# Four conditional layers with shared and top-two routed expert MLPs

A Trainium2 kernel in raw Bass, and a series of changes to it. Each change is traced through the code, then its result is given.

Eight batches of 128 columns pass through two conditional linear layers, a shared expert with top-two routed experts, and a gated third layer chosen by the first routed expert. The sync queue loads expert weights into rotating homes, the scalar engine rounds weights and evaluates activations, Pool forms the remainders left by that rounding, the tensor engine multiplies, and the vector engine routes, gates and adds. For batches 1 to 6 each routed gate and up weight is used as a rounded part in the four-slot ring `wide_h` plus a remainder. Every engine runs its own program in order, and counted semaphores such as `u_done`, `hid_ready`, `down_done`, `wide_high` and `out_done` order the engines and the reuse of each buffer.

## The inputs

The reference program's inputs, by name, type and shape:

~~~text
x: float32 [8, 128, 128]
cond_8: float32 [8, 8]
L0_cond_W_base: float32 [128, 128]
L0_cond_b_base: float32 [128]
L0_cond_As: float32 [8, 16, 128]
L0_cond_Bs: float32 [8, 128, 16]
L1_cond_weight: float32 [8, 128, 128]
L1_cond_mask: float32 [128, 128]
L1_cond_bias: float32 [128]
L2_cond_skill_gate: float32 [8, 128, 512]
L2_cond_skill_up: float32 [8, 128, 512]
L2_cond_skill_down: float32 [8, 512, 128]
L2_cond_shared_gate: float32 [128, 512]
L2_cond_shared_up: float32 [128, 512]
L2_cond_shared_down: float32 [512, 128]
L3_cond_W_up: float32 [8, 256, 128]
L3_cond_b_up: float32 [8, 256]
L3_cond_W_gate: float32 [8, 256, 128]
L3_cond_b_gate: float32 [8, 256]
L3_cond_W_down: float32 [8, 128, 256]
L3_cond_b_down: float32 [8, 128]
~~~

## The kernel

This version passes the check below. Parts that the changes do not touch are left out, as marked.

~~~python
import concourse.bass as bass
from concourse import mybir
from contextlib import ExitStack
B, S, C = 8, 128, 128
E = 8
R = 16
I = 512
H = 256
T = I // 128
HC = H // 128
OL = E * C // 128
OH = C // OL
HALF = B // 2
N = HALF * S
Q = N // 2
TOP_K = 2
SCALING = 32.0 / R
STOP_SCALE = 1.0 / 12
NSH = 2 * T
LOWEST = -3.0e38
QUAD = 32
PAIRS, THIRD = 7, 3
RING = 4
IN_BANK = 4
TURNED = range(1, B - 1)
HEAD = 2 * C + B + B * E
_WIDTHS = [C, C, 1, 1, (2 * HC + 1) * E]
REST_PARTS = [(sum(_WIDTHS[:n]), width) for n, width in enumerate(_WIDTHS)]
REST = sum(_WIDTHS)
WARM = 6
def build(nc, x, head, rest_in, shared, skill, layer3, out):
    fp32, fp32r, i32 = mybir.dt.float32, mybir.dt.float32r, mybir.dt.int32
    ALU, ACT, AX = mybir.AluOpType, mybir.ActivationFunctionType, mybir.AxisListType
    ctx = ExitStack()
    with ctx:
        ctx.enter_context(nc.allow_non_contiguous_dma(reason="columns of biases"))
        def sb(name, shape, dt=fp32):
            return ctx.enter_context(nc.sbuf_tensor(name, shape, dt))
        def sem(name):
            return ctx.enter_context(nc.semaphore(name))
        def both(rounded, plain, shape):
            with nc.sbuf_tensor(rounded, shape, fp32r) as first:
                pass
            return first, sb(plain, shape)
# ... lines 45 to 51 left out
        rank = sb("rank", [128, TOP_K, B])
        hot1 = sb("hot1", [128, B, E])
        rest = sb("rest", [128, B, E])
        chosen = sb("chosen", [128, B * TOP_K], i32)
# ... lines 56 to 72 left out
        base_t, mask_t, b0col, b1col, bias3 = (rest_sb[:, at:at + n] for at, n in REST_PARTS)
        bias_t = bias3.rearrange("p (n e) -> p n e", e=E)
        base_i = sb("base_i", [128, C])
        zeros = nc.const_aps.tensor(0.0, [128, 128], fp32)
# ... lines 77 to 100 left out
        w3_homes = [w3[:, n, :, :] for n in range(THIRD)] + [late_w3[:, 3 * n:3 * (n + 1), :] for n in range(2)]
        bias_hot = sb("bias_hot", [128, 2 * HC + 1, B, E])
        bsel = sb("bsel", [128, 2 * HC + 1, B])
        half_bias = sb("half_bias", [128, HC, B])
        x3_t = sb("x3_t", [C, 4, S])
# ... lines 106 to 111 left out
        bank = [ctx.enter_context(nc.psum_tensor(f"bank{n}", [128, 512], fp32)) for n in range(8)]
        g_ps, u_ps = bank[0:2], bank[2:4]
        shg_ps = [bank[0], bank[1], bank[6]]
        def shu_ps(k):
            return bank[7] if k == 2 else (bank[2], bank[3], bank[4])[k % 3]
        def tanh3(b):
            return bank[7][:, HC * S:2 * HC * S].rearrange("p (c s) -> p c s", c=HC) if b < IN_BANK else x3b[:, :, :]
# ... lines 119 to 151 left out
        def columns(b):
            return bass.DynSlice(b * S, S)
        def at_least(v, n):
            return not isinstance(v, int) or v >= n
        def is_last(b):
            return isinstance(b, int) and b == B - 1
        def out_bank(b):
            return bank[0] if is_last(b) else bank[6]
        def up3_ps(b, c):
            return (bank[3], bank[2])[c] if is_last(b) else bank[7]
        def gate3_ps(b, c):
            return (bank[1], bank[4])[c] if is_last(b) else bank[5]
        def fills(b, q):
            return (b - q) // 2 + 1
        def acc_ps(b):
            return bank[0] if is_last(b) else bank[4]
        def pair_of(b, k):
            p = TOP_K * b + k
            return homes[p % len(homes)], pair_in[p % len(homes)], p // len(homes) + 1
        def low_of(b, k):
            return lows[(TOP_K * b + k) % len(homes)]
        def third_of(b):
            return w3_homes[b % len(w3_homes)], w3_in[b % len(w3_homes)], b // len(w3_homes) + 1
        def ring_at(b, k):
            return TOP_K * (b - TURNED[0]) + k
        def down_at(b, k):
            return NSH + TOP_K * b + k + 1
        def swaps(b):
            return len([a for a in TURNED if a <= b and a % 2 == b % 2])
        def stores_landed(sp):
            for q in range(2):
                sp.wait_ge(stored[q], 16 * (B // 2))
        with nc.Block() as block:
            @block.sync
            def _(sp):
# ... lines 187 to 190 left out
                def expert(b, k):
                    return sp.value_load(chosen[0:1, bass.DynSlice(TOP_K * b + k, 1)], min_val=0, max_val=E - 1)
                def load_pair(b, k, e):
                    w, landed, _ = pair_of(b, k)
                    part = 1 if b in TURNED else 0
                    sp.dma_start(w, skill[bass.DynSlice(e, 1), :, part:part + 3, :].rearrange("o p n i -> (o p) n i")).then_inc(landed, 16)
                def swap(b):
                    q = b % 2
                    sp.wait_ge(turned_ready, TOP_K * (b - TURNED[0] + 1))
                    if b - 2 in TURNED:
                        sp.wait_ge(down_done, down_at(b - 2, 1))
                    for a in range(T):
                        sp.dma_start(hid_t[q][:, a, :, :], turned[q][QUAD * a:QUAD * (a + 1), :, :, :]).then_inc(swapped[q], 16)
                def load_w3(b, e, used=None):
                    if used is not None:
                        sp.wait_ge(out_done, used)
                    w, landed, _ = third_of(b)
                    sp.dma_start(w, layer3[bass.DynSlice(e, 1), :, :, :].rearrange("o p n h -> (o p) n h")).then_inc(landed, 16)
                def store(b, q):
                    sp.wait_ge(out_ready, b + 1)
                    sp.dma_start(out[bass.DynSlice(b, 1), :, :].rearrange("o c s -> (o c) s"),
                                 out_sb[:, q, :]).then_inc(stored[q], 16)
                picked = {}
                def pick(b, k):
                    picked[b, k] = expert(b, k)
                def load(b, k):
                    load_pair(b, k, picked[b, k])
                pick(0, 0)
                load(0, 0)
                pick(0, 1)
                load(0, 1)
                pick(1, 0)
                load(1, 0)
                load_w3(0, picked[0, 0])
                for b, k in ((1, 1), (2, 0), (2, 1), (3, 0)):
                    pick(b, k)
                    load(b, k)
                pick(3, 1)
                sp.wait_ge(sh_low, 3)
                load(3, 1)
                load_w3(1, picked[1, 0])
                load_w3(2, picked[2, 0])
                for b in range(4, B):
                    pick(b, 0)
                    pick(b, 1)
                sp.wait_ge(down_done, NSH)
                load(4, 0)
                load(4, 1)
                load(5, 0)
                swap(1)
                sp.wait_ge(down_done, down_at(0, 0))
                load(5, 1)
                sp.wait_ge(down_done, down_at(0, 1))
                load(6, 0)
                swap(2)
                load_w3(3, picked[3, 0])
                store(0, 0)
                swap(3)
                sp.wait_ge(down_done, down_at(1, 0))
                load(6, 1)
                load_w3(4, picked[4, 0])
                sp.wait_ge(down_done, down_at(1, 1))
                load(7, 0)
                swap(4)
                sp.wait_ge(down_done, down_at(2, 0))
                load(7, 1)
                load_w3(5, picked[5, 0], 1)
                swap(5)
                load_w3(6, picked[6, 0], 2)
                store(1, 1)
                swap(6)
                load_w3(7, picked[7, 0], 3)
                for b in range(2, B - 2):
                    store(b, b % 2)
                store(B - 2, 0)
                store(B - 1, 1)
            @block.gpsimd
            def _(pool):
                pool.memset(ident[:, :], 0.0).then_inc(pool_step, 1)
                pool.wait_ge(pool_step, 1)
                pool.affine_select(out=ident[:, :], in_=ident[:, :], compare_op=ALU.not_equal, fill=1.0, base=0,
                                   pattern=[[-1, 128]], channel_multiplier=1).then_inc(consts, 1)
                pool.iota(rev[:, :], [[-1, E]], base=E, channel_multiplier=0,
                          allow_small_or_imprecise_dtypes=True).then_inc(consts, 1)
                pool.wait_ge(consts, 1)
                pool.wait_ge(rest_landed, 16)
                pool.wait_ge(b_mixed, HALF)
                pool.tensor_tensor(base_i[:, :], base_t, ident[:, :], ALU.add).then_inc(base_ready, 1)
                def shared_low_part(n):
                    pool.wait_ge(sh_high, n + 1)
                    pool.tensor_tensor(shared_l[:, n, :], shared_sb[:, n, :], shared_h[:, n, :].bitcast(fp32),
                                       ALU.subtract).then_inc(sh_low, 1)
                pool.wait_ge(val2_ready, 1)
                shared_low_part(0)
                shared_low_part(1)
                pool.wait_ge(ranked, 1)
                pool.tensor_scalar(chosen[:, :].rearrange("p (b k) -> p k b", k=TOP_K), rank[:, :, :], -1.0, float(E),
                                   ALU.mult, ALU.add).then_inc(routed, 1)
                pool.wait_ge(x2_low, 1)
                shared_low_part(2)
                def wide_low_part(b, k, m):
                    w, _, _ = pair_of(b, k)
                    pool.wait_ge(wide_high, 2 * ring_at(b, k) + m + 1)
                    pool.tensor_tensor(low_of(b, k)[:, m, :], w[:, m, :], wide_h[:, ring_at(b, k) % RING, m, :].bitcast(fp32),
                                       ALU.subtract).then_inc(wide_low, 1)
                def hidden_low_part(k):
                    pool.wait_ge(hid_high, k + 1)
                    pool.tensor_tensor(hid_l[:, k % 3, :], hid[:, k % 2, :], hid_h[:, k % 3, :].bitcast(fp32),
                                       ALU.subtract).then_inc(hid_low, 1)
# ... lines 300 to 314 left out
            def _(act):
# ... lines 316 to 321 left out
                def round_shared(n):
                    act.wait_ge(gate_up_in if n < 2 else shared_down_in, 16)
                    act.activation(shared_h[:, n, :], shared_sb[:, n, :], ACT.Copy).then_inc(sh_high, 1)
                def stream1(n):
                    act.wait_ge(x1_done, n + 1)
                    act.activation(x1_t[:, Q * n:Q * (n + 1)], x1_ps[n][:, 0:Q], ACT.Identity, bias=b0col).then_inc(x1_ready, 1)
# ... lines 328 to 333 left out
                act.wait_ge(shifted_ready, 2)
                act.activation(expo_all[:, :], shifted_all[:, :], ACT.Exp).then_inc(expo_ready, 1)
                act.preload_act_table(ACT.Gelu_apprx_tanh)
                def gelu_step(k, n, ps):
                    act.wait_ge(g_done, k + 1)
                    if at_least(k, 2):
                        act.wait_ge(hid_ready, k - 1)
                    act.activation(gelu[:, n, :], ps[:, :], ACT.Gelu_apprx_tanh).then_inc(gelu_ready, 1)
                def halve3(b):
                    act.wait_ge(bias_ready, 1)
                    act.wait_ge(up3_done, HC * (b + 1))
                    if at_least(b, 1):
                        act.wait_ge(gate3_ready, HC * b)
                        act.wait_ge(tanh3_ready, b)
                    for c in range(HC):
                        act.activation(half3[:, c, :], up3_ps(b, c)[:, S * c:S * (c + 1)], ACT.Identity,
                                       bias=half_bias[:, c, b:b + 1], scale=0.5).then_inc(half3_ready, 1)
                def tanh_step(b):
                    act.wait_ge(half3_ready, HC * (b + 1))
                    if at_least(b, 1):
                        act.wait_ge(hid3_ready, HC * b)
                    act.activation(tanh3(b), half3[:, :, :], ACT.Tanh).then_inc(tanh3_ready, 1)
                def silu_step(b, q):
                    for c in range(HC):
                        act.wait_ge(up3_done, HC * b + c + 1)
                        act.activation(silu3[:, q, c, :], up3_ps(b, c)[:, S * c:S * (c + 1)], ACT.Silu,
                                       bias=bsel[:, c, b:b + 1]).then_inc(silu3_ready, 1)
                def add_bias3(b, q):
                    act.wait_ge(x3_ready, b + 1)
                    act.activation(x3b[:, q, :], x3_t[:, b % 4, :], ACT.Identity, bias=bsel[:, 2 * HC, b:b + 1]).then_inc(x3b_ready, 1)
                def round_part(b, k, m):
                    w, landed, fill = pair_of(b, k)
                    if m == 0:
                        act.wait_ge(landed, 16 * fill)
                        if ring_at(b, k) >= RING:
                            act.wait_ge(u_done, NSH + TOP_K * (b - 2) + k + 1)
                    act.activation(wide_h[:, ring_at(b, k) % RING, m, :], w[:, m, :], ACT.Copy).then_inc(wide_high, 1)
                def round_pair(b, k):
                    for m in range(2):
                        round_part(b, k, m)
                def round_batch(b):
                    for k in range(TOP_K):
                        round_pair(b, k)
                def gelus(b):
                    for k in range(TOP_K):
                        gelu_step(NSH + TOP_K * b + k, k, g_ps[k])
                def round_hidden(k):
                    act.wait_ge(hid_ready, k + 1)
                    if k >= 3:
                        act.wait_ge(down_done, k - 2)
                    act.activation(hid_h[:, k % 3, :], hid[:, k % 2, :], ACT.Copy).then_inc(hid_high, 1)
                gelu_step(0, 0, shg_ps[0])
                for k in range(1, NSH):
                    gelu_step(k, k % 2, shg_ps[k % 3])
                    round_hidden(k - 1)
                    if k >= 4:
                        round_part(1, (k - 4) // 2, (k - 4) % 2)
                round_hidden(NSH - 1)
                gelus(0)
                round_batch(2)
                gelus(1)
                round_batch(3)
                halve3(0)
                tanh_step(0)
                gelus(2)
                round_batch(4)
                gelus(3)
                round_batch(5)
                gelus(4)
                round_pair(6, 0)
                halve3(1)
                tanh_step(1)
                for b in range(5, B):
                    gelus(b)
                    if b == 5:
                        round_pair(6, 1)
                    halve3(b - 3)
                    tanh_step(b - 3)
                halve3(B - 3)
                tanh_step(B - 3)
                act.preload_act_table(ACT.Silu)
                silu_step(B - 2, 0)
                silu_step(B - 1, 1)
                add_bias3(B - 2, 0)
                add_bias3(B - 1, 1)
            @block.vector
            def _(dve):
                steps = [0]
                def then(ins):
                    steps[0] += 1
                    ins.then_inc(dve_step, 1)
                    dve.wait_ge(dve_step, steps[0])
                def over_e(a):
                    return a.unsqueeze(2).broadcast_to([128, B, E])
                def over_b(a):
                    return a.unsqueeze(1).broadcast_to([128, B, a.shape[1]])
                cond3 = condb.rearrange("p (b e) -> p b e", e=E)
                dve.wait_ge(consts, 2)
                steps[0] += 1
                dve.reduce_sum(delta[:, :], ident[:, :].rearrange("p (e o) -> p o e", o=OH), axis=AX.X).then_inc(dve_step, 1)
                dve.wait_ge(head_in, 16)
                for b in range(HALF):
                    dve.tensor_scalar(b_mix[:, b, :], b_sb, wcol[:, b:b + 1], None, ALU.mult).then_inc(b_mixed, 1)
                dve.wait_ge(dve_step, steps[0])
                dve.tensor_tensor(mix1[:, :].rearrange("p (b o) -> p b o", o=OH), delta[:, :].unsqueeze(1).broadcast_to([128, B, OH]),
                                  wcol.unsqueeze(2).broadcast_to([128, B, OH]), ALU.mult).then_inc(mix1_ready, 1)
                then(dve.reduce_max(m1[:, :], cond3, axis=AX.X))
                dve.tensor_tensor(shifted, cond3, over_e(m1[:, :]), ALU.subtract).then_inc(shifted_ready, 1)
                def weights0(h):
                    dve.wait_ge(p0_done, h + 1)
                    if h == 0:
                        dve.wait_ge(base_ready, 1)
                    dve.scalar_tensor_tensor(p0[:, HALF * h:HALF * (h + 1), :], bank[3 + h][:, :].rearrange("c (b o) -> c b o", o=C),
                                             SCALING, base_i[:, :].unsqueeze(1).broadcast_to([C, HALF, C]),
                                             ALU.mult, ALU.add).then_inc(p0_ready, 1)
                def weights1(h):
                    dve.wait_ge(p1_done, h + 1)
                    if h == 0:
                        dve.wait_ge(rest_landed, 16)
                    ols = slice(h * (OL // 2), (h + 1) * (OL // 2))
                    dve.tensor_tensor(
                        p1[:, :, :].rearrange("t b (ol oh) -> t ol b oh", oh=OH)[:, ols, :, :],
                        bank[5 + h][:, :].rearrange("t (ol b oh) -> t ol b oh", b=B, oh=OH),
                        mask_t.rearrange("t (ol oh) -> t ol oh", oh=OH)[:, ols, :].unsqueeze(2)
                        .broadcast_to([128, OL // 2, B, OH]), ALU.mult).then_inc(p1_ready, 1)
                def route_first():
                    dve.wait_ge(shifted_ready, 1)
                    then(dve.scalar_tensor_tensor(val[:, :, :], shifted, 0.0, over_b(rev[:, :]), ALU.is_equal, ALU.mult))
                    then(dve.reduce_max(rank[:, 0, :], val[:, :, :], axis=AX.X))
                def leave_first():
                    then(dve.tensor_tensor(hot1[:, :, :], val[:, :, :], over_e(rank[:, 0, :]), ALU.is_equal))
                    steps[0] += 1
                    dve.scalar_tensor_tensor(rest[:, :, :], hot1[:, :, :], LOWEST, cond3, ALU.mult, ALU.add).then_inc(dve_step, 1)
                def route_second():
                    dve.wait_ge(dve_step, steps[0])
                    then(dve.reduce_max(m2[:, :], rest[:, :, :], axis=AX.X))
                    dve.tensor_tensor(behind, m2[:, :], m1[:, :], ALU.subtract).then_inc(shifted_ready, 1)
                    then(dve.tensor_tensor(eq[:, :, :], rest[:, :, :], over_e(m2[:, :]), ALU.is_equal))
                    dve.tensor_tensor(val2[:, :, :], eq[:, :, :], over_b(rev[:, :]), ALU.mult).then_inc(val2_ready, 1)
                def rank_second():
                    dve.wait_ge(val2_ready, 1)
                    dve.reduce_max(rank[:, 1, :], val2[:, :, :], axis=AX.X).then_inc(ranked, 1)
                route_first()
                leave_first()
# ... lines 478 to 483 left out
                def stream2(dst, done, first, last, ps):
                    if dst is x2_h:
                        dve.wait_ge(x2_done, last)
                    dve.scalar_tensor_tensor(dst[:, Q * first:Q * last], ps, b1col, x1_t[:, Q * first:Q * last],
                                             ALU.add, ALU.add).then_inc(done, 1)
                def stream2_rest(h):
                    dve.wait_ge(x2_ready, 2 + h)
                    dve.tensor_tensor(x2_l[:, N * h:N * (h + 1)], x2_t[:, N * h:N * (h + 1)],
                                      x2_h[:, N * h:N * (h + 1)].bitcast(fp32), ALU.subtract).then_inc(x2_low, 1)
                for dst, done in ((x2_h, x2_high), (x2_t, x2_ready)):
                    for n in range(2):
                        stream2(dst, done, n, n + 1, x2_ps[n][:, 0:Q])
                stream2_rest(0)
                for dst, done in ((x2_h, x2_high), (x2_t, x2_ready)):
                    stream2(dst, done, 2, 4, bank[4][:, :])
                def mark(ins):
                    steps[0] += 1
                    ins.then_inc(dve_step, 1)
                def settled():
                    dve.wait_ge(dve_step, steps[0])
                def first_share():
                    dve.wait_ge(expo_ready, 1)
                    then(dve.reduce_sum(total[:, :], expo, axis=AX.X))
                    mark(dve.reciprocal(pk[:, :, 0], total[:, :]))
                def second_share():
                    settled()
                    mark(dve.tensor_tensor(pk[:, :, 1], expo2, pk[:, :, 0], ALU.mult))
                def share_sum():
                    settled()
                    mark(dve.reduce_sum(pksum[:, :], pk[:, :, :], axis=AX.X))
                def share_scale():
                    settled()
                    mark(dve.reciprocal(rpksum[:, :], pksum[:, :]))
                def norm_shares():
                    settled()
                    mark(dve.tensor_tensor(wnorm[:, :, :], pk[:, :, :],
                                           rpksum[:, :].unsqueeze(2).broadcast_to([128, B, TOP_K]), ALU.mult))
                def weight_part():
                    settled()
                    mark(dve.tensor_scalar(wpart[:, :, :], wnorm[:, :, :], 1.0 - STOP_SCALE, None, ALU.mult))
                def expert_weights():
                    settled()
                    mark(dve.scalar_tensor_tensor(wsel[:, :].rearrange("p (b k) -> p b k", k=TOP_K), wnorm[:, :, :],
                                                  STOP_SCALE, wpart[:, :, :], ALU.mult, ALU.add))
                def bias_columns():
                    n = 2 * HC + 1
                    then(dve.tensor_tensor(bias_hot[:, :, :, :], bias_t.unsqueeze(2).broadcast_to([128, n, B, E]),
                                           hot1[:, :, :].unsqueeze(1).broadcast_to([128, n, B, E]), ALU.mult))
                    then(dve.reduce_sum(bsel[:, :, :], bias_hot[:, :, :, :], axis=AX.X))
                    dve.tensor_scalar(half_bias[:, :, :], bsel[:, 0:HC, :], 0.5, None, ALU.mult).then_inc(bias_ready, 1)
                def hidden(k, n, weight=None):
                    dve.wait_ge(gelu_ready, k + 1)
                    dve.wait_ge(u_done, k + 1)
                    if 2 <= k < NSH + 2:
                        dve.wait_ge(hid_low, k - 1)
                    elif NSH + 2 <= k < NSH + 4:
                        dve.wait_ge(down_done, down_at(0, n))
                    if weight is None:
                        dve.tensor_tensor(hid[:, n, :], gelu[:, n, :], shu_ps(k)[:, :], ALU.mult).then_inc(hid_ready, 1)
                    else:
                        dve.scalar_tensor_tensor(hid[:, n, :], gelu[:, n, :], wsel[:, bass.DynSlice(weight, 1)],
                                                 u_ps[n][:, :], ALU.mult, ALU.mult).then_inc(hid_ready, 1)
                def add_shared(h):
                    dve.wait_ge(down_done, T * (h + 1))
                    dve.tensor_tensor(x2s[:, N * h:N * (h + 1)], sh_acc[h][:, :], x2_t[:, N * h:N * (h + 1)],
                                      ALU.add).then_inc(x2s_ready, 1)
                def turn(b, k):
                    q = b % 2
                    dve.wait_ge(hid_ready, NSH + TOP_K * b + k + 1)
                    if b - 2 in TURNED:
                        dve.wait_ge(swapped[q], 16 * T * swaps(b - 2))
                    dve.transpose(turned[q][:, :, k, :], hid[:, k, :].rearrange("p (j s) -> p j s", j=T)).then_inc(turned_ready, 1)
                def residual(b):
                    dve.wait_ge(down_done, down_at(b, 1))
                    if at_least(b, 4):
                        dve.wait_ge(out_ready, b - 3)
                    dve.tensor_tensor(x3_t[:, b % 4, :], acc_ps(b)[:, 0:S], x2s[:, columns(b)], ALU.add).then_inc(x3_ready, 1)
                def result(b, q):
                    dve.wait_ge(out_done, b + 1)
                    dve.wait_ge(x3_ready, b + 1)
                    if at_least(b, 2):
                        dve.wait_ge(stored[q], 16 * (fills(b, q) - 1))
                    dve.scalar_tensor_tensor(out_sb[:, q, :], out_bank(b)[:, 0:S], bsel[:, 2 * HC, bass.DynSlice(b, 1)],
                                             x3_t[:, b % 4, :], ALU.add, ALU.add).then_inc(out_ready, 1)
                def result_sum(b, q):
                    dve.wait_ge(out_done, b + 1)
                    dve.wait_ge(x3b_ready, b - (B - 2) + 1)
                    dve.wait_ge(stored[q], 16 * (fills(b, q) - 1))
                    dve.tensor_tensor(out_sb[:, q, :], out_bank(b)[:, 0:S], x3b[:, q, :], ALU.add).then_inc(out_ready, 1)
                def gated3(b):
                    dve.wait_ge(half3_ready, HC * (b + 1))
                    dve.wait_ge(gate3_done, HC * (b + 1))
                    if at_least(b, 1):
                        dve.wait_ge(hid3_ready, HC * b)
                    for c in range(HC):
                        dve.scalar_tensor_tensor(gate3[:, c, :], gate3_ps(b, c)[:, S * c:S * (c + 1)],
                                                 bsel[:, HC + c, bass.DynSlice(b, 1)], half3[:, c, :],
                                                 ALU.add, ALU.mult).then_inc(gate3_ready, 1)
                def silu_gate3(b, q):
                    dve.wait_ge(gate3_ready, HC * (b + 1))
                    if at_least(b, 2):
                        dve.wait_ge(out_done, b - 1)
                    dve.wait_ge(tanh3_ready, b + 1)
                    dve.scalar_tensor_tensor(hid3[:, q, :, :], tanh3(b), 1.0, gate3[:, :, :],
                                             ALU.add, ALU.mult).then_inc(hid3_ready, HC)
                def gated_silu3(b, q):
                    for c in range(HC):
                        if c == 0 or is_last(b):
                            dve.wait_ge(gate3_done, HC * b + (c + 1 if is_last(b) else HC))
                        dve.wait_ge(silu3_ready, HC * (b - (B - 2)) + c + 1)
                        if c == 0:
                            dve.wait_ge(out_done, b - 1)
                        dve.scalar_tensor_tensor(hid3[:, q, c, :], gate3_ps(b, c)[:, S * c:S * (c + 1)],
                                                 bsel[:, HC + c, b:b + 1], silu3[:, q, c, :],
                                                 ALU.add, ALU.mult).then_inc(hid3_ready, 1)
                def expert_hidden(b, k):
                    hidden(NSH + TOP_K * b + k, k, TOP_K * b + k)
                    if b in TURNED:
                        turn(b, k)
                def layer3(b):
                    gated3(b)
                    silu_gate3(b, b % 2)
                hidden(0, 0)
                stream2_rest(1)
                hidden(1, 1)
                first_share()
                hidden(2, 0)
                second_share()
                hidden(3, 1)
                share_sum()
                hidden(4, 0)
                share_scale()
                hidden(5, 1)
                norm_shares()
                hidden(6, 0)
                weight_part()
                hidden(7, 1)
                expert_weights()
                settled()
                expert_hidden(0, 0)
                expert_hidden(0, 1)
                add_shared(0)
                expert_hidden(1, 0)
                add_shared(1)
                residual(0)
                expert_hidden(1, 1)
                bias_columns()
                layer3(0)
                expert_hidden(2, 0)
                expert_hidden(2, 1)
                expert_hidden(3, 0)
                result(0, 0)
                expert_hidden(3, 1)
                residual(1)
                expert_hidden(4, 0)
                expert_hidden(4, 1)
                residual(2)
                layer3(1)
                for b in range(5, B):
                    expert_hidden(b, 0)
                    expert_hidden(b, 1)
                    result(b - 4, b % 2)
                    residual(b - 2)
                    layer3(b - 3)
                gated3(B - 3)
                residual(B - 2)
                silu_gate3(B - 3, 1)
                result(B - 4, 0)
                result(B - 3, 1)
                residual(B - 1)
                gated_silu3(B - 2, 0)
                gated_silu3(B - 1, 1)
                result_sum(B - 2, 0)
                result_sum(B - 1, 1)
            @block.tensor
            def _(pe):
                for _ in range(WARM):
                    pe.matmul(bank[6][:, 0:128], zeros, zeros, start=True, stop=True)
                def mix0(first, last, mixed, count):
                    pe.wait_ge(mixed, count)
                    if first == 0:
                        pe.wait_ge(head_in, 16)
                    h, at = first // HALF, first % HALF
                    mm = pe.matmul(bank[3 + h][:, C * at:C * (at + last - first)], a_sb,
                                   b_mix[:, first:last, :].rearrange("p b o -> p (b o)"), start=True, stop=True)
                    if last % HALF == 0:
                        mm.then_inc(p0_done, 1)
                def mix1_part(begin, end):
                    for a in range(begin, end):
                        h, n = a // (OL // 2), a % (OL // 2)
                        mm = pe.matmul(bank[5 + h][:, 128 * n:128 * (n + 1)], rest_sb[:, REST + C * a:REST + C * (a + 1)], mix1[:, :], start=True, stop=True)
                        if n == OL // 2 - 1:
                            mm.then_inc(p1_done, 1)
                def product0(h):
                    pe.wait_ge(p0_ready, h + 1)
                    pe.wait_ge(x_loaded, 16)
                    for n in range(HALF):
                        b = HALF * h + n
                        mm = pe.matmul(x1_ps[b // 2][:, S * (b % 2):S * (b % 2 + 1)], p0[:, b, :], x_t[:, columns(b)],
                                       start=True, stop=True)
                        if b % 2 == 1:
                            mm.then_inc(x1_done, 1)
                def product1(h):
                    pe.wait_ge(p1_ready, 2)
                    for n in range(HALF):
                        b = HALF * h + n
                        if n % 2 == 0:
                            pe.wait_ge(x1_ready, b // 2 + 1)
                        ps = x2_ps[n // 2][:, S * (n % 2):S * (n % 2 + 1)] if h == 0 else bank[4][:, S * n:S * (n + 1)]
                        mm = pe.matmul(ps, p1[:, b, :], x1_t[:, columns(b)], start=True, stop=True)
                        if n % 2 == 1:
                            mm.then_inc(x2_done, 1)
# ... lines 696 to 706 left out
                def shared_ps(k, m):
                    return ((shg_ps[k % 3], g_done), (shu_ps(k), u_done))[m]
# ... lines 709 to 720 left out
                def shared_middle(k, m):
                    h, t = k // T, k % T
                    ps, _ = shared_ps(k, m)
                    if k == 0:
                        pe.wait_ge(sh_low, m + 1)
                    pe.matmul(ps[:, :], shared_l[:, m, 128 * t:128 * (t + 1)], x2_h[:, N * h:N * (h + 1)], start=False, stop=False)
                def shared_low(k, m):
                    h, t = k // T, k % T
                    ps, done = shared_ps(k, m)
                    if m == 0 and t == 0:
                        pe.wait_ge(x2_low, h + 1)
                    pe.matmul(ps[:, :], shared_h[:, m, 128 * t:128 * (t + 1)], x2_l[:, N * h:N * (h + 1)], start=False, stop=True).then_inc(done, 1)
                def shared_down(k):
                    h, t, n = k // T, k % T, k % 3
                    pe.wait_ge(hid_high, k + 1)
                    if k == 0:
                        pe.wait_ge(sh_low, 3)
                    pe.matmul(sh_acc[h][:, :], shared_h[:, 2, C * t:C * (t + 1)], hid_h[:, n, :], start=(t == 0), stop=False)
                    pe.matmul(sh_acc[h][:, :], shared_l[:, 2, C * t:C * (t + 1)], hid_h[:, n, :], start=False, stop=False)
                    pe.wait_ge(hid_low, k + 1)
                    pe.matmul(sh_acc[h][:, :], shared_h[:, 2, C * t:C * (t + 1)], hid_l[:, n, :], start=False, stop=(t == T - 1)
                              ).then_inc(down_done, 1)
                def gate_up(b, k):
                    step = NSH + TOP_K * b + k
                    w, landed, fill = pair_of(b, k)
                    pe.wait_ge(hid_ready, step - 1)
                    pe.wait_ge(landed, 16 * fill)
                    for n, (ps, done) in enumerate(((g_ps[k], g_done), (u_ps[k], u_done))):
                        for t in range(T):
                            mm = pe.matmul(ps[:, S * t:S * (t + 1)], w[:, 1 + n, 128 * t:128 * (t + 1)], x2_t[:, columns(b)],
                                           start=True, stop=True)
                        mm.then_inc(done, 1)
                def gate_up_wide(b, k):
                    n = ring_at(b, k)
                    pe.wait_ge(hid_ready, NSH + TOP_K * b + k - 1)
                    for m, (ps, done) in enumerate(((g_ps[k], g_done), (u_ps[k], u_done))):
                        pe.wait_ge(wide_high, 2 * n + m + 1)
                        pe.matmul(ps[:, :], x2_h[:, S * b:S * (b + 1)], wide_h[:, n % RING, m, :], start=True, stop=False)
                        pe.matmul(ps[:, :], x2_l[:, S * b:S * (b + 1)], wide_h[:, n % RING, m, :], start=False, stop=False)
                        pe.wait_ge(wide_low, 2 * n + m + 1)
                        pe.matmul(ps[:, :], x2_h[:, S * b:S * (b + 1)], low_of(b, k)[:, m, :], start=False, stop=True).then_inc(done, 1)
# ... lines 762 to 788 left out
                def both_chunks3(b, q, n):
                    for c in range(HC):
                        product3(b, q, n, c)
                def down3(b, q):
                    out_ps, (w, _, _) = out_bank(b), third_of(b)
                    for c in range(HC):
                        if c == 0 or is_last(b):
                            pe.wait_ge(hid3_ready, HC * b + (c + 1 if is_last(b) else HC))
                        if c == 0 and at_least(b, 1) and not is_last(b):
                            pe.wait_ge(out_ready, b)
                        mm = pe.matmul(out_ps[:, 0:S], w[:, 2, C * c:C * (c + 1)], hid3[:, q, c, :],
                                       start=(c == 0), stop=(c == HC - 1))
                    mm.then_inc(out_done, 1)
                def layer3(b):
                    both_chunks3(b, b % 2, 0)
                    both_chunks3(b, b % 2, 1)
# ... lines 805 to 832 left out
                gate_up_wide(1, 1)
                layer3(0)
                gate_up_wide(2, 0)
                gate_up_wide(2, 1)
# ... lines 837 to 844 left out
                down(2, 1)
                layer3(1)
                for b in range(5, B - 1):
                    gate_up_wide(b, 0)
# ... lines 849 to 851 left out
                    down(b - 2, 1)
                    layer3(b - 3)
                gate_up(B - 1, 0)
                gate_up(B - 1, 1)
                down3(B - 5, 1)
                down(B - 3, 0)
                down(B - 3, 1)
                layer3(B - 4)
                down(B - 2, 0)
                layer3(B - 3)
                down(B - 2, 1)
                down3(B - 4, 0)
# ... lines 864 to 875 left out
def kernel(**inputs):
# ... lines 877 to 880 left out
    def of(name):
        return _np.asarray(inputs[name])
    def gated(gate, up, down):
        lead = gate.shape[:-2]
        down = _np.swapaxes(down.reshape(*lead, T, 128, C), -3, -2).reshape(*lead, 128, I)
        return _np.stack([gate, up, down], axis=-2)
    def gated_twice(gate, up, down):
        plain = down.reshape(E, T, 128, C).transpose(0, 2, 1, 3).reshape(E, 128, I)
        by_quadrant = down.reshape(E, T, T, QUAD, C).transpose(0, 3, 1, 2, 4).reshape(E, 128, I)
        return _np.stack([plain, gate, up, by_quadrant], axis=2)
    up3, gate3 = (_np.swapaxes(of(name), 1, 2) for name in ("L3_cond_W_up", "L3_cond_W_gate"))
    down3 = of("L3_cond_W_down").reshape(E, C, HC, 128).transpose(0, 3, 2, 1).reshape(E, 128, H)
    bias3 = _np.concatenate([of("L3_cond_b_up").reshape(E, HC, 128), of("L3_cond_b_gate").reshape(E, HC, 128),
                             of("L3_cond_b_down").reshape(E, 1, 128)], axis=1)
    cond = of("cond_8")
    weight1 = of("L1_cond_weight").reshape(E, OL, OH, C).transpose(0, 2, 1, 3).reshape(128, OL * C)
    arrays = {
        "in_x": of("x").transpose(2, 0, 1).reshape(C, B * S),
        "in_head": _np.concatenate([of("L0_cond_As").reshape(128, C), _np.swapaxes(of("L0_cond_Bs"), 1, 2).reshape(128, C),
                                    _np.repeat(cond.T, R, axis=0), _np.repeat(cond.reshape(1, B * E), 128, axis=0)], axis=1),
        "in_rest": _np.concatenate([
            of("L0_cond_W_base").T, of("L1_cond_mask").T,
            of("L0_cond_b_base").reshape(C, 1), of("L1_cond_bias").reshape(C, 1),
            bias3.transpose(2, 1, 0).reshape(128, -1), weight1], axis=1),
        "in_shared": gated(of("L2_cond_shared_gate"), of("L2_cond_shared_up"), of("L2_cond_shared_down")),
        "in_skill": gated_twice(of("L2_cond_skill_gate"), of("L2_cond_skill_up"), of("L2_cond_skill_down")),
        "in_layer3": _np.stack([up3, gate3, down3], axis=2),
    }
    nc = _bacc.Bacc("TRN2", target_bir_lowering=False, num_devices=1)
    args = []
    for name, a in arrays.items():
        arrays[name] = _np.ascontiguousarray(a)
        args.append(nc.dram_tensor(name, a.shape, _mybir.dt.from_np(a.dtype), kind="ExternalInput").ap())
    args.append(nc.dram_tensor("out_x", (B, C, S), _mybir.dt.float32, kind="ExternalOutput").ap())
# ... lines 915 to 917 left out
~~~

## The check

Each version is built for the chip and then run in the instruction-level simulator with its race detector on. The run must end, and the outputs must be finite and agree with the reference within bounds. A version can fail by a data race (a PSUM bank conflict among them), a semaphore race, a deadlock, NaN or inf, wrong values, a read of memory that it has not written, or a refusal by the build. The simulator fills memory that was never written with NaN and refuses most reads of bytes that still belong to an earlier tile.

## Change 1, to the kernel above

~~~diff
--- before.py
+++ after.py
@@ -525,11 +525,15 @@
                     settled()
                     mark(dve.scalar_tensor_tensor(wsel[:, :].rearrange("p (b k) -> p b k", k=TOP_K), wnorm[:, :, :],
                                                   STOP_SCALE, wpart[:, :, :], ALU.mult, ALU.add))
+                def bias_pick():
+                    n = 2 * HC + 1
+                    mark(dve.tensor_tensor(bias_hot[:, :, :, :], bias_t.unsqueeze(2).broadcast_to([128, n, B, E]),
+                                           hot1[:, :, :].unsqueeze(1).broadcast_to([128, n, B, E]), ALU.mult))
                 def bias_columns():
-                    n = 2 * HC + 1
-                    then(dve.tensor_tensor(bias_hot[:, :, :, :], bias_t.unsqueeze(2).broadcast_to([128, n, B, E]),
-                                           hot1[:, :, :].unsqueeze(1).broadcast_to([128, n, B, E]), ALU.mult))
-                    then(dve.reduce_sum(bsel[:, :, :], bias_hot[:, :, :, :], axis=AX.X))
+                    settled()
+                    mark(dve.reduce_sum(bsel[:, :, :], bias_hot[:, :, :, :], axis=AX.X))
+                def bias_halves():
+                    settled()
                     dve.tensor_scalar(half_bias[:, :, :], bsel[:, 0:HC, :], 0.5, None, ALU.mult).then_inc(bias_ready, 1)
                 def hidden(k, n, weight=None):
                     dve.wait_ge(gelu_ready, k + 1)
@@ -609,10 +613,13 @@
                 first_share()
                 hidden(2, 0)
                 second_share()
+                bias_pick()
                 hidden(3, 1)
                 share_sum()
+                bias_columns()
                 hidden(4, 0)
                 share_scale()
+                bias_halves()
                 hidden(5, 1)
                 norm_shares()
                 hidden(6, 0)
@@ -623,17 +630,16 @@
                 expert_hidden(0, 0)
                 expert_hidden(0, 1)
                 add_shared(0)
+                add_shared(1)
                 expert_hidden(1, 0)
-                add_shared(1)
                 residual(0)
                 expert_hidden(1, 1)
-                bias_columns()
-                layer3(0)
                 expert_hidden(2, 0)
                 expert_hidden(2, 1)
+                layer3(0)
                 expert_hidden(3, 0)
+                expert_hidden(3, 1)
                 result(0, 0)
-                expert_hidden(3, 1)
                 residual(1)
                 expert_hidden(4, 0)
                 expert_hidden(4, 1)
~~~

The vector engine's bias computation is split into `bias_pick`, `bias_columns` and `bias_halves`, spread among the shared `hidden` steps, while `add_shared(1)` moves earlier and `layer3(0)` and `result(0, 0)` move later. Two things are to be checked: whether `expert_hidden(2, 1)` and `expert_hidden(3, 1)` can finish without the `hid3_ready` and `out_ready` increments now behind them, and whether each bias stage waits for the writes it reads.

`expert_hidden(2, 1)` is step 13: it waits `gelu_ready` 14, `u_done` 14 and `hid_ready` 14. On the scalar queue `gelus(2)` follows `halve3(0)` and `tanh_step(0)`, which need `bias_ready` 1, `up3_done` 2 and `half3_ready` 2, and for batch 0 skip the waits on `hid3_ready` and `gate3_ready`. `expert_hidden(3, 1)` adds `swapped[1]` 64. `swap(1)` and the loads that `round_batch(4)` uses stand ahead of `store(0, 0)`, the sync queue's wait on `out_ready` 1, and `layer3(0)` has already run. `add_shared(1)` waits `down_done` 8, less than the 9 that `expert_hidden(1, 0)` awaits. On the tensor queue `layer3(0)` is followed at once by `gate_up_wide(2, 0)` and `gate_up_wide(2, 1)`, so `u_done` 14 does not stand behind batch 0's `down3`, which awaits `hid3_ready` 2. Nothing closes a circle.

`bias_pick` reads `hot1`, written through `then`, which waits on the spot, and `bias_t` in `rest_sb`, whose landing `weights1` awaits on this engine. It marks its write of `bias_hot`. `bias_columns` calls `settled()`, covering that mark, and marks `bsel`; `bias_halves` settles again before reading it. The Trainium skill's page "VectorE: DVE Perf Modes" states that the drain does not make a same-engine read-after-write safe and that a semaphore does. `halve3` awaits `bias_ready`. Each stage is ordered.

Verdict: it passes the check.

Result: the version passed the check.

## Change 2, to the kernel above

This one passes the check and is taken as given; a later change starts from it.

~~~diff
--- before.py
+++ after.py
@@ -236,25 +236,25 @@
                 sp.wait_ge(down_done, NSH)
                 load(4, 0)
                 load(4, 1)
+                load_w3(3, picked[3, 0])
+                swap(1)
                 load(5, 0)
-                swap(1)
                 sp.wait_ge(down_done, down_at(0, 0))
                 load(5, 1)
+                load_w3(4, picked[4, 0])
+                swap(2)
                 sp.wait_ge(down_done, down_at(0, 1))
                 load(6, 0)
-                swap(2)
-                load_w3(3, picked[3, 0])
+                load_w3(5, picked[5, 0], 1)
                 store(0, 0)
                 swap(3)
                 sp.wait_ge(down_done, down_at(1, 0))
                 load(6, 1)
-                load_w3(4, picked[4, 0])
                 sp.wait_ge(down_done, down_at(1, 1))
                 load(7, 0)
                 swap(4)
                 sp.wait_ge(down_done, down_at(2, 0))
                 load(7, 1)
-                load_w3(5, picked[5, 0], 1)
                 swap(5)
                 load_w3(6, picked[6, 0], 2)
                 store(1, 1)
@@ -400,13 +400,11 @@
                 gelus(3)
                 round_batch(5)
                 gelus(4)
-                round_pair(6, 0)
+                round_batch(6)
                 halve3(1)
                 tanh_step(1)
                 for b in range(5, B):
                     gelus(b)
-                    if b == 5:
-                        round_pair(6, 1)
                     halve3(b - 3)
                     tanh_step(b - 3)
                 halve3(B - 3)
~~~

## Change 3, on top of change 2

~~~diff
--- before.py
+++ after.py
@@ -236,25 +236,25 @@
                 sp.wait_ge(down_done, NSH)
                 load(4, 0)
                 load(4, 1)
-                load_w3(3, picked[3, 0])
+                load(5, 0)
                 swap(1)
-                load(5, 0)
                 sp.wait_ge(down_done, down_at(0, 0))
                 load(5, 1)
-                load_w3(4, picked[4, 0])
-                swap(2)
                 sp.wait_ge(down_done, down_at(0, 1))
                 load(6, 0)
-                load_w3(5, picked[5, 0], 1)
+                swap(2)
+                load_w3(3, picked[3, 0])
                 store(0, 0)
                 swap(3)
                 sp.wait_ge(down_done, down_at(1, 0))
                 load(6, 1)
+                load_w3(4, picked[4, 0])
                 sp.wait_ge(down_done, down_at(1, 1))
                 load(7, 0)
                 swap(4)
                 sp.wait_ge(down_done, down_at(2, 0))
                 load(7, 1)
+                load_w3(5, picked[5, 0], 1)
                 swap(5)
                 load_w3(6, picked[6, 0], 2)
                 store(1, 1)
@@ -405,6 +405,8 @@
                 tanh_step(1)
                 for b in range(5, B):
                     gelus(b)
+                    if b == 5:
+                        round_pair(6, 1)
                     halve3(b - 3)
                     tanh_step(b - 3)
                 halve3(B - 3)
~~~

The sync queue's loads, swaps and `load_w3` calls take a later-loading order, and the scalar loop calls `round_pair(6, 1)` at `b == 5`, with `round_batch(6)` kept ahead of it. Two things are to be checked: whether every write to a `wide_h` slot is ordered against that slot's readers on the other engines, and whether `load(6, 1)` needs nothing queued behind `round_batch(6)`.

`round_batch(6)` issues `round_part` for (6, 0) and (6, 1); the loop then issues `round_pair(6, 1)` again behind `gelus(5)`. `ring_at(6, 1)` is 11, slot 3. Beyond its pair's landing, the repeated write waits only `u_done` 18, the count of (4, 1). The first copy's readers are `wide_low_part` on Pool and `gate_up_wide(6, 1)`, which ends at `u_done` 22. The second write is not ordered against them.

`load(6, 1)` follows `store(0, 0)`, needing `out_ready` 1, and `swap(3)`, needing `turned_ready` 6 and `down_done` 12. The scalar work for those, `tanh_step(0)` and `gelus(3)`, precedes `round_batch(6)`, so the pair lands.

The repeated copy's input breaks first, since it is read before the slot is written. `low_of` takes the pair's own index, and the remainder tensor overlays the pair as `both` arranges. The first pass raises `wide_high` to 23, which releases Pool to write the remainder over `w[:, 0, :]` while the scalar queue still has `halve3(1)`, `tanh_step(1)` and `gelus(5)`. The second `Copy` reads bytes now belonging to the remainder; a chip would round as weights whatever remainders Pool had written by then.

Verdict: it reads memory that it has not written, or goes out of bounds.

Result: the version read memory that it had not written, or went out of bounds.

~~~text
RuntimeError: Attempt to read data for sbuf tensor pair_w (id: 49) accessed memory that's potentially conflicting with
  - pair_low (line 42, 
~~~

## Change 4, to the kernel above

~~~diff
--- before.py
+++ after.py
@@ -236,19 +236,20 @@
                 sp.wait_ge(down_done, NSH)
                 load(4, 0)
                 load(4, 1)
+                load_w3(3, picked[3, 0])
+                swap(1)
                 load(5, 0)
-                swap(1)
                 sp.wait_ge(down_done, down_at(0, 0))
                 load(5, 1)
+                load_w3(4, picked[4, 0])
+                swap(2)
                 sp.wait_ge(down_done, down_at(0, 1))
                 load(6, 0)
-                swap(2)
-                load_w3(3, picked[3, 0])
+                load_w3(5, picked[5, 0], 1)
                 store(0, 0)
                 swap(3)
                 sp.wait_ge(down_done, down_at(1, 0))
                 load(6, 1)
-                load_w3(4, picked[4, 0])
                 sp.wait_ge(down_done, down_at(1, 1))
                 load(7, 0)
                 swap(4)
@@ -400,7 +401,7 @@
                 gelus(3)
                 round_batch(5)
                 gelus(4)
-                round_pair(6, 0)
+                round_batch(6)
                 halve3(1)
                 tanh_step(1)
                 for b in range(5, B):
~~~

The sync queue gains earlier `load_w3` calls for batches 3, 4 and 5 and reorders nearby swaps and pair loads, and `round_batch(6)` replaces `round_pair(6, 0)` before `halve3(1)`. Two things are to be checked: whether every write to a `wide_h` slot is ordered against that slot's readers, and whether every `load_w3` into a `w3_homes` entry is ordered against the matmuls that read it.

`round_batch(6)` rounds (6, 1), and the loop still holds `round_pair(6, 1)` at `b == 5`, so slot 3 is written twice. The second write waits `u_done` 18, which belongs to (4, 1), while `gate_up_wide(6, 1)` reads the slot until `u_done` 22. Its input is worse. `low_of` uses the pair's index, and the remainder tensor overlays the pair as `both` arranges. `wide_low_part(6, 1, 0)` is released at `wide_high` 23 by the first pass and writes over `w[:, 0, :]`. Ahead of the second `Copy`, `gelus(5)` awaits `g_done` 20, whose matmul awaited `wide_low` 19; that remainder is the 23rd. The read of the pair is unordered with Pool's write.

`load_w3(5, picked[5, 0], 1)` now appears twice, behind `load(6, 0)` and behind `load(7, 1)`. Both fill entry 0 and wait `out_done` 1, batch 0's count, so the second is unordered against the first. Batch 5's matmuls, in `layer3(B - 3)`, stand behind `gate_up(B - 1, 0)`, which needs `hid_ready` 21 and hence `gelus(6)`, queued behind the second rounding. The pair race comes before those matmuls.

Verdict: it fails with a data race.

Result: the version failed with a data race.

~~~text
RaceCondition: Single-core race (core 0)
READ(pair_w) without proper synchronization with prior op WRITE(pair_low) which is Pool instruction #44, but this READ is only synchronized with Pool instructions through #40.
Prior Instruction I-489 :  PL TensorTensor wait:S[wide_high]>=23 out=[dt.float32r@pair_low_set+3072:[[10752, 128], [1, 512]]] in=[dt.float32@pair_w_set+3072:[[10752, 128], [1, 512]], dt.float32@wide_h_set+3072:[[4096, 128], [1, 512]]] op=AluOpType.subtract  update:S[wide_low]++1
Current Instruction I-660 : ACT Activation wait:S[u_done]>=18 out=[dt.float32r@wide_h_set+3072:[[4096, 128], [1, 512]]] in=[dt.float32@pair_w_set+3072:[[10752, 128], [1, 512]], 0, 1, 0] func=ActivationFunctionType.Copy  update:S[wide_high]++1
~~~
